# Four-layer audio tower: Mamba, product keys, mixtures of experts, attention

A Trainium2 kernel in raw Bass, and a series of changes to it. Each change is traced through the code, then its result is given.

The kernel carries 4 sequences of 735 tokens by 64 features, each as `NT` = 6 tiles of 128 partitions, through a chain of stages, and each stage is one or more `nc.Block` bodies with one instruction stream per engine. Weights stay in SBUF, stage scratch comes from one arena through `take` and `free`, and PSUM is addressed by bank through `c.ps`. In `experts` the tensor engine writes hidden blocks into bank pairs of 0 to 3, the scalar engine activates them into the rotating `hid` buffers, a second matmul sums each expert into bank 4 or 5, and the vector engine weights the result into `acc`. Counting semaphores such as `h1`, `act_done`, `downed` and `yused` order these steps. `Fetch` spreads the product-key row gathers over the stages: the Pool queue fills four slots, the vector engine eats them, and `landed` and `used` order the two.

## The inputs

The reference program's inputs, by name, type and shape:

~~~text
x: float32 [4, 750, 64]
L0_tok_w_real: float32 [64, 64, 16]
L0_tok_w_imag: float32 [64, 64, 16]
L0_tok_phases: float32 [16]
L0_attn_f_in_w: float32 [256, 64]
L0_attn_f_conv_w: float32 [128, 4]
L0_attn_f_conv_b: float32 [128]
L0_attn_f_xproj_w: float32 [36, 128]
L0_attn_f_dt_w: float32 [128, 4]
L0_attn_f_dt_b: float32 [128]
L0_attn_f_A_log: float32 [128, 16]
L0_attn_f_D: float32 [128]
L0_attn_f_out_w: float32 [64, 128]
L0_attn_b_in_w: float32 [256, 64]
L0_attn_b_conv_w: float32 [128, 4]
L0_attn_b_conv_b: float32 [128]
L0_attn_b_xproj_w: float32 [36, 128]
L0_attn_b_dt_w: float32 [128, 4]
L0_attn_b_dt_b: float32 [128]
L0_attn_b_A_log: float32 [128, 16]
L0_attn_b_D: float32 [128]
L0_attn_b_out_w: float32 [64, 128]
L0_ffn_Wq_pk: float32 [64, 512]
L0_ffn_pk_keys: float32 [2, 64, 8, 32]
L0_ffn_Wq: float32 [64, 512]
L0_ffn_keys_table: float32 [32768, 64]
L0_ffn_values_table: float32 [32768, 64]
L0_ffn_Wo: float32 [512, 64]
L1_attn_A: float32 [64]
L1_attn_B: float32 [64, 64]
L1_attn_C: float32 [64, 64]
L1_attn_h0: float32 [64]
L1_ffn_gamma: float32 [64]
L1_ffn_beta: float32 [64]
L1_ffn_Wr: float32 [64, 8]
L1_ffn_br: float32 [8]
L1_ffn_W1: float32 [8, 64, 128]
L1_ffn_b1: float32 [8, 128]
L1_ffn_W2: float32 [8, 128, 64]
L1_ffn_b2: float32 [8, 64]
L2_attn_wq: float32 [1024, 64]
L2_attn_wkv: float32 [128, 64]
L2_attn_wo: float32 [64, 1024]
L2_attn_q_norm_w: float32 [64]
L2_attn_k_norm_w: float32 [64]
L2_ffn_gate_w: float32 [64, 8]
L2_ffn_gate_b: float32 [8]
L2_ffn_w1: float32 [8, 64, 256]
L2_ffn_b1: float32 [8, 256]
L2_ffn_w2: float32 [8, 256, 64]
L2_ffn_b2: float32 [8, 64]
L3_attn_Wqk: float32 [128, 64]
L3_attn_Wv: float32 [64, 64]
L3_attn_Wpos: float32 [8, 3]
L3_attn_bpos: float32 [8]
L3_attn_Wproj: float32 [64, 64]
L3_attn_bproj: float32 [64]
L3_attn_gating: float32 [8]
L3_ffn_gate_w: float32 [64, 8]
L3_ffn_gate_b: float32 [8]
L3_ffn_W1: float32 [8, 64, 128]
L3_ffn_b1: float32 [8, 128]
L3_ffn_W2: float32 [8, 128, 64]
L3_ffn_b2: float32 [8, 64]
~~~

## The kernel

This version passes the check below. Parts that the changes do not touch are left out, as marked.

~~~python
import numpy as np
import concourse.bass as bass
from concourse import mybir
from concourse.alu_op_type import AluOpType as ALU
ACT = mybir.ActivationFunctionType
AX = mybir.AxisListType
F32 = mybir.dt.float32
BF16 = mybir.dt.bfloat16
U32 = mybir.dt.uint32
I32 = mybir.dt.int32
P = 128
B = 4
S_IN = 750
TAPS = 16
T = S_IN - TAPS + 1
NT = -(-T // P)
TP = NT * P
TAIL = T - (NT - 1) * P
TW = 736
D = 64
XC = TP + TAPS + 1
LN_EPS = 1e-5
BIG = 3.0e38
FMAX = 3.4028235e38
DI, DS, DTR, DC = 128, 16, 4, 4
PH, NK, DK, TOPK = 8, 64, 32, 16
NKV = NK * NK
ROW = [TOPK // (a + 1) for a in range(TOPK)]
START = [sum(ROW[:a]) for a in range(TOPK)]
NCAND = sum(ROW)
GROUPS = [(a, ROW.count(ROW[a]), ROW[a]) for a in range(TOPK) if a == 0 or ROW[a] != ROW[a - 1]]
E = 8
CAP = -(-5 * B * T // (4 * E))
QH, WINDOW = 16, 128
RMS_EPS = 1.1920929e-07
GH, GD = 8, 8
SPLIT = 3
GK = SPLIT * 32
DOFF = (NT - 1) * P
DCOLS = DOFF + T
def weight_layout():
    w = {"ident": (P, P), "cos": (P, TP), "sin": (P, TP), "masks": (P, 2 * P), "blockones": (P, P),
         "ones": (P, P), "tri": (P, P), "iota": (P, 64), "headoff": (P, PH * TOPK), "valid": (P, NT),
         "bsel": (96, 32), "parts": (P, SPLIT)}
    for d in "fb":
        w |= {d + "_in": (D, 2 * DI), d + "_cw": (DI, DC), d + "_cb": (DI, 1), d + "_xp": (DI, DTR + 2 * DS),
              d + "_dtw": (DTR, DI), d + "_dtb": (DI, 1), d + "_alog": (DI, DS), d + "_D": (DI, 1), d + "_out": (DI, D)}
    w |= {"pk_wq": (D, PH * D), "pk_wo": (P, 4 * D)}
    w |= {"ssm_A": (D, 1), "ssm_h0": (D, 1), "ssm_B": (D, D), "ssm_C": (D, D)}
    w |= {"gamma": (P, D), "beta": (P, D)}
    for m, f in (("m1", 128), ("m2", 256), ("m3", 128)):
        w |= {m + "_g": (D + 1, E), m + "_w1": (D, E * f), m + "_b1": (P, E * f // P), m + "_w2": (P, E * f // P * D),
              m + "_b2": (P, E * D)}
    w |= {"wa_q": (D, QH * D), "wa_qs": (D, QH * D), "wa_k": (D, P), "wa_ks": (D, P), "wa_v": (D, D),
          "wa_qn": (P, 1), "wa_kn": (P, 1), "wa_o": (P, QH * D * D // P)}
    w |= {"ga_q": (D, D), "ga_k": (D, D), "ga_v": (D, D), "ga_wpos": (P, GH * 3), "ga_bpos": (P, GH),
          "ga_g": (P, GH), "ga_o": (D, D), "ga_ob": (P, D)}
    return w
def setup_layout():
    return {"cv_r": (P, TAPS // 2 * D), "cv_i": (P, TAPS // 2 * D), "cv_ph": (P, TAPS // 2),
            "pk_q": (DK, 2 * PH * D), "pk_k": (DK, 2 * PH * NK)}
def columns(layout):
    at, place = 0, {}
    for name, (rows, cols) in layout.items():
        place[name] = (rows, at, cols)
        at += cols
    return place, at
class Core:
    def __init__(self, nc):
        self.nc = nc
        self.place, total = columns(weight_layout())
        self.w = nc.alloc_sbuf_tensor("weights", [P, total], F32)
        self.ps = nc.alloc_psum_tensor("psum", [P, 8, 512], F32)
        self.kept = {}
        self.last = None
        def sb(name, shape, dt=F32):
            return nc.alloc_sbuf_tensor(name, shape, dt)
# ... lines 78 to 105 left out
    def W(self, name):
        rows, at, cols = self.place[name]
        return self.w[0:rows, at:at + cols]
    def take(self, cols, rows=P, dt=F32):
        at = self.at
        self.at += cols
        assert self.at <= ARENA, (self.at, ARENA)
        v = self.arena[0:rows, at:at + cols]
        return v if dt == F32 else v.bitcast(dt)
    def free(self, at=0):
        self.at = at
    def sems(self, stage, names):
        if stage not in self.kept:
            self.kept[stage] = [self.nc.alloc_semaphore(f"{stage}_{n}") for n in names]
        return self.kept[stage]
    def clear(self, pool, *stages):
        for s in stages:
            if s and self.kept[s]:
                pool.sem_clear(range(self.kept[s][0].num, self.kept[s][-1].num + 1))
ARENA = 12224
def one(b):
    return bass.ds(b, 1)
HALF = TOPK // 2
SLOTS = 4
LEAD = 2
class Fetch:
    def __init__(self, c):
        self.c = c
        self.rows = [c.nc.alloc_sbuf_tensor(f"fetched_{s}", [P, HALF, 2 * D], F32) for s in range(SLOTS)]
        self.part = c.nc.alloc_sbuf_tensor("fetched_sum", [P, 2 * D], F32)
        self.landed = [c.nc.alloc_semaphore(f"rows_landed_{s}") for s in range(SLOTS)]
        self.used, self.chain = c.nc.alloc_semaphore("rows_used"), c.nc.alloc_semaphore("rows_chain")
        self.total = 2 * NT * PH
        self.eaten = 0
        self.active = False
    def start(self, table, every):
        self.table, self.active, self.every = table, True, every
        self.started = self.eaten = self.links = 0
        self.credit = 0.0
    def limit(self):
        return min(self.total, self.eaten + LEAD) * HALF if self.active else 0
    def issue(self, pool, upto, most=1 << 30):
        c = self.c
        while self.active and self.started < upto and most:
            f, k = divmod(self.started, HALF)
            s = f % SLOTS
            if f >= SLOTS and k == 0:
                pool.wait_ge(self.used, f - SLOTS + 1)
            n = f // 2 * TOPK + f % 2 * HALF + k
            pool.indirect_dma_start(self.rows[s][:, k, :], None, self.table,
                                    bass.IndirectOffsetOnAxis(ap=c.idx[:, n:n + 1], axis=0)).then_inc(self.landed[s], 16)
            self.started += 1
            most -= 1
# ... lines 159 to 165 left out
    def link(self, dve, ins):
        self.links += 1
        ins.then_inc(self.chain, 1)
        dve.wait_ge(self.chain, self.links)
# ... lines 170 to 188 left out
            def _(dve):
                while self.eaten < self.total:
                    self.eat(dve)
            @block.gpsimd
            def _(pool):
                c.clear(pool, c.last)
                self.issue(pool, self.total * HALF)
                for s in range(SLOTS):
                    pool.wait_ge(self.landed[s], 16 * HALF * (self.total // SLOTS))
        with c.nc.Block() as block:
            @block.gpsimd
            def _(pool):
                pool.dma_reset(range(self.landed[0].num, self.landed[-1].num + 1))
                pool.sem_clear(range(self.landed[0].num, self.chain.num + 1))
        c.last = None
        self.active = False
def linker(eng, sem, start=0):
    n = [start]
    def link(ins):
        n[0] += 1
        ins.then_inc(sem, 1)
        eng.wait_ge(sem, n[0])
    return link
def bc(ap, shape, axis):
    return ap.unsqueeze(axis).to_broadcast(shape)
def setup(c, weights, raw):
    nc = c.nc
    place, total = columns(setup_layout())
# ... lines 217 to 224 left out
    with nc.Block() as block:
        @block.sync
        def _(sp):
            sp.dma_start(rw[:, :], raw).then_inc(loaded, 16)
            sp.dma_start(c.w[:, :], weights).then_inc(loaded, 16)
        @block.scalar
        def _(act):
            act.wait_ge(loaded, 32)
            for k, d in enumerate("fb"):
                act.activation(c.An[:, k, :], c.W(d + "_alog"), ACT.Exp).then_inc(anz, 1)
            act.activation(c.sg[:, :], c.W("ga_g"), ACT.Sigmoid).then_inc(gz, 1)
            act.wait_ge(trig, 1)
            act.activation(tr[2], tr[0], ACT.Sin, scale=TWO_PI).then_inc(trig, 1)
            act.activation(tr[3], tr[1], ACT.Sin, scale=TWO_PI).then_inc(trig, 1)
# ... lines 239 to 270 left out
        def _(pe):
            pe.wait_ge(loaded, 32)
            for n in range(2 * PH):
                last = pe.matmul(c.ps[0:D, n // PH, n % PH * NK:(n % PH + 1) * NK], R("pk_q")[:, n * D:(n + 1) * D],
                                 R("pk_k")[:, n * NK:(n + 1) * NK], start=True, stop=True)
            last.then_inc(folded, 1)
    c.last = "setup"
TWO_PI = 6.283185307179586
ROUND = 12582912.0
# ... lines 280 to 286 left out
        def _(sp):
            sp.dma_start(xT[:, 0:XC - 1], x[bass.ds(b * P, P), :]).then_inc(loaded, 16)
        @block.tensor
        def _(pe):
            pe.wait_ge(loaded, 16)
            for i in range(NT):
                for m in range(TAPS // 2):
                    last = pe.matmul(c.ps[:, 0, i * D:(i + 1) * D], xT[:, i * P + 2 * m:(i + 1) * P + 2 * m],
                                     c.convw[:, m, :], start=(m == 0), stop=(m == TAPS // 2 - 1))
            last.then_inc(made, 1)
        @block.vector
        def _(dve):
            c.fetch.hook(dve, 8)
            c.fetch.hook(dve, 8)
            dve.wait_ge(made, 1)
            nc.vector.tensor_copy(c.h[:, :, :].rearrange("p t d -> p (t d)"), c.ps[:, 0, 0:NT * D])
        @block.gpsimd
        def _(pool):
            c.clear(pool, c.last)
            c.fetch.issue(pool, c.fetch.limit())
    c.last = "conv"
def norm(c, src, affine=None, stage="ln"):
# ... lines 309 to 313 left out
    with nc.Block() as block:
        @block.vector
        def _(dve):
# ... lines 317 to 325 left out
            if affine:
                link(nc.vector.tensor_tensor(c.y[:, :, :], c.y[:, :, :], bc(r, full, 2), ALU.mult))
                link(nc.vector.tensor_tensor(c.y[:, :, :], c.y[:, :, :], bc(affine[0], full, 1), ALU.mult))
                nc.vector.tensor_tensor(c.y[:, :, :], c.y[:, :, :], bc(affine[1], full, 1), ALU.add).then_inc(normed, 1)
            else:
                nc.vector.tensor_tensor(c.y[:, :, :], c.y[:, :, :], bc(r, full, 2), ALU.mult).then_inc(normed, 1)
            c.fetch.hook(dve, 5)
        @block.tensor
        def _(pe):
            pe.wait_ge(normed, 1)
            for i in range(NT):
                last = pe.transpose(c.ps[0:D, i // 4, i % 4 * P:(i % 4 + 1) * P], c.y[:, i, :], c.W("ident"))
                if i in (3, NT - 1):
                    last.then_inc(turned, 1)
        @block.scalar
        def _(act):
            act.wait_ge(var, 1)
            nc.scalar.activation(std, v, ACT.Sqrt).then_inc(root, 1)
            for k, (lo, hi) in enumerate(((0, 4), (4, NT))):
                act.wait_ge(turned, k + 1)
                nc.scalar.activation(c.yT[0:D, lo * P:hi * P], c.ps[0:D, k, 0:(hi - lo) * P], ACT.Copy)
        @block.gpsimd
        def _(pool):
            c.clear(pool, c.last)
            c.fetch.issue(pool, c.fetch.limit())
    c.last = stage
def mamba(c):
    nc = c.nc
    c.free()
    H = TW // 2
# ... lines 356 to 377 left out
    with nc.Block() as block:
# ... lines 379 to 503 left out
        def _(pool):
            c.clear(pool, c.last)
            nc.gpsimd.memset(xin[:, 0:DC - 1], 0.0).then_inc(padded, 1)
            for k in range(2):
                nc.gpsimd.memset(yd[k][:, TW:TP], 0.0).then_inc(padded, 1)
            for k, d in enumerate("fb"):
                c.fetch.issue(pool, sums[k * DS][0])
# ... lines 511 to 523 left out
def topk(c, b):
# ... lines 525 to 561 left out
    with nc.Block() as block:
        @block.tensor
        def _(pe):
            for i in range(NT):
                if i >= 2:
                    pe.wait_ge(copied, i - 1)
                for s in range(2):
                    last = pe.matmul(c.ps[:, i % 2 * 2 + s, :], c.yT[0:D, i * P:(i + 1) * P],
                                     c.fold[:, s, :, :].rearrange("p h k -> p (h k)"), start=True, stop=True)
                last.then_inc(scored, 1)
# ... lines 572 to 585 left out
        def _(dve):
            link = linker(dve, chain)
            nc.vector.tensor_copy(c.hall[:, one(b), :], c.h[:, :, :].rearrange("p t d -> p (t d)").unsqueeze(1))
            for i in range(NT):
# ... lines 590 to 609 left out
                nc.vector.tensor_tensor(shifted, best, best[:, :, 0:1].to_broadcast([P, PH, TOPK]),
                                        ALU.subtract).then_inc(shift, 1)
                link(nc.vector.tensor_copy(posf, pos))
                iota = c.W("iota")[:, 0:NCAND]
                HH = PH // 2
# ... lines 615 to 629 left out
        def _(pool):
            c.clear(pool, c.last)
            c.fetch.issue(pool, c.fetch.limit())
    c.last = "topk"
def pk_project(c, kv, q, kT):
# ... lines 635 to 637 left out
    with nc.Block() as block:
        @block.tensor
        def _(pe):
            u = 0
            for hp in range(PH // 2):
                for s in range(2):
                    if u >= 4:
                        pe.wait_ge(copied, u - 3)
                    pe.matmul(c.ps[:, u % 4, 0:TP // 2], c.W("pk_wq")[:, hp * P:(hp + 1) * P],
                              c.yT[0:D, s * TP // 2:(s + 1) * TP // 2], start=True, stop=True).then_inc(made, 1)
                    u += 1
            for hp in range(PH // 2):
# ... lines 650 to 657 left out
        def _(act):
            for u in range(n_units):
                act.wait_ge(made, u + 1)
                hp, s = u % 8 // 2, u % 2
                dst = (q[:, s * NT // 2:(s + 1) * NT // 2, hp, :] if u < 8 else
                       kT[:, hp, s * TP // 2:(s + 1) * TP // 2].rearrange("p (t n) -> p t n", n=P))
                nc.scalar.activation(dst, c.ps[:, u % 4, 0:TP // 2].rearrange("p (t n) -> p t n", n=P), ACT.Copy,
                                     scale=(float(D) ** -0.5 if u < 8 else 1.0)).then_inc(copied, 1)
        @block.vector
        def _(dve):
            nc.vector.tensor_copy(c.pv[:, :, :], c.kv[:, :, 1, :])
        @block.gpsimd
        def _(pool):
            c.clear(pool, c.last)
            c.fetch.issue(pool, c.fetch.limit())
    c.last = "pkp"
def attention(c, heads, span, q, k, v, dv, out, masks=None, rowscale=None, finish=None, pos=None):
# ... lines 675 to 714 left out
    with nc.Block() as block:
        @block.tensor
        def _(pe):
# ... lines 718 to 756 left out
            def turn_back(j):
                pe.wait_ge(lift, j + 1)
                for g in range(heads // per):
                    last = pe.transpose(O(j)[:, g * P:(g + 1) * P], lifted[:, g * P:(g + 1) * P], c.W("ident"))
                last.then_inc(back, 1)
            if not pos:
                scores(0)
# ... lines 764 to 793 left out
        def _(act):
            def lift_sums(j):
                act.wait_ge(summed, of[(j + 1) * heads - 1][-1] + 1)
                if j:
                    act.wait_ge(back, j)
                nc.scalar.activation(lifted, O(j), ACT.Copy).then_inc(lift, 1)
            def line(u):
# ... lines 801 to 828 left out
        def _(dve):
            link = linker(dve, chain)
            def end_tile(j):
                dve.wait_ge(back, j + 1)
                z = zs[:, j * heads:(j + 1) * heads]
                link(nc.vector.reciprocal(rz, z))
                if finish:
                    finish(j, z, rz, O(j), link).then_inc(normed, 1)
                else:
                    nc.vector.tensor_tensor(out[:, j, :].rearrange("p (h d) -> p h d", h=heads),
                                            O(j).rearrange("p (h d) -> p h d", h=heads),
                                            bc(rz, [P, heads, dv], 2), ALU.mult).then_inc(normed, 1)
            for u, (j, h) in enumerate(units):
                w = cols(j)
# ... lines 843 to 853 left out
                else:
                    nc.vector.tensor_reduce(nb[:, u:u + 1], src, AX.X, ALU.max, negate=True).then_inc(biased, 1)
                if u:
                    for n in of[u - 1]:
# ... lines 858 to 867 left out
        def _(pool):
            c.clear(pool, c.last)
            c.fetch.issue(pool, c.fetch.limit())
    c.last = "attention"
    c.free(at)
def project(c, src, weight, chunks, bias=None):
# ... lines 874 to 882 left out
    with nc.Block() as block:
# ... lines 884 to 903 left out
        def _(act):
            for n, (i, a, b) in enumerate(groups):
                act.wait_ge(tready, n + 1)
                if n >= 2:
                    act.wait_ge(done, n - 1)
                nc.scalar.activation(turned[n % 2][0:width, 0:(b - a) * P], c.ps[0:width, n % 2, 0:(b - a) * P],
                                     ACT.Copy).then_inc(copied, 1)
        @block.vector
        def _(dve):
            link = linker(dve, chain)
            if bias is not None:
                link(nc.vector.tensor_tensor(c.h[:, :, :], c.h[:, :, :], bc(bias, [P, NT, D], 1), ALU.add))
            for _ in groups:
                c.fetch.hook(dve, 1.6)
            dve.wait_ge(done, len(groups))
            hf = c.h[:, :, :].rearrange("p t d -> p (t d)")
            nc.vector.tensor_tensor(hf, hf, c.ps[:, 7, 0:NT * D], ALU.add)
        @block.gpsimd
        def _(pool):
            c.clear(pool, c.last)
            c.fetch.issue(pool, c.fetch.limit())
    c.last = "project"
    c.free(at)
def ssm(c):
# ... lines 928 to 931 left out
    with nc.Block() as block:
# ... lines 933 to 957 left out
        def _(pool):
            c.clear(pool, c.last)
            nc.gpsimd.memset(st[:, TW:TP], 0.0).then_inc(zero, 1)
            c.fetch.issue(pool, c.fetch.limit())
    c.last = "ssm"
def experts(c, m, kind, func, nf):
    nc = c.nc
    c.free()
    HB = TP // 2
    lg, ex, eq0, eq1, cw, t8 = (c.take(NT * E).rearrange("p (t e) -> p t e", e=E) for _ in range(6))
    top = c.take(NT * 8).rearrange("p (t e) -> p t e", e=8)
    topi = c.take(NT * 8, dt=U32).rearrange("p (t e) -> p t e", e=8)
    topf = c.take(NT * 8).rearrange("p (t e) -> p t e", e=8)
    s1, s2, s3, s4 = (c.take(NT) for _ in range(4))
    run = c.take(NT * E).rearrange("p (t e) -> p t e", e=E)
    hid = [c.take(TP) for _ in range(4)]
    acc = c.take(NT * D).rearrange("p (t d) -> p t d", d=D)
    tmp = c.take(NT * D).rearrange("p (t d) -> p t d", d=D)
    good = c.take(NT * D, dt=U32).rearrange("p (t d) -> p t d", d=D)
    lim = c.take(NT * D).rearrange("p (t d) -> p t d", d=D)
    chain, gated, h1, act_done, downed, yused, sh, exd, hot, counted = c.sems(
        m, ["chain", "gated", "h1", "act", "down", "y_used", "shifted", "exp", "hot", "counted"])
    full8, fullD = [P, NT, E], [P, NT, D]
    steps = [(e, f) for e in range(E) for f in range(nf)]
    F = nf * P
    with nc.Block() as block:
        @block.tensor
        def _(pe):
            for i in range(NT):
                last = pe.matmul(c.ps[:, 7, i * E:(i + 1) * E], c.yT[:, i * P:(i + 1) * P], c.W(m + "_g"),
                                 start=True, stop=True)
            last.then_inc(gated, 1)
            def down(e):
                pe.wait_ge(act_done, nf * (e + 1))
                if e >= 2:
                    pe.wait_ge(yused, e - 1)
                for i in range(NT):
                    for f in range(nf):
                        w2 = c.W(m + "_w2")[:, (f * E + e) * D:(f * E + e + 1) * D]
                        last = pe.matmul(c.ps[:, 4 + e % 2, i * D:(i + 1) * D],
                                         hid[(e * nf + f) % 4][:, i * P:(i + 1) * P], w2, start=(f == 0),
                                         stop=(f == nf - 1))
                last.then_inc(downed, 1)
            for n, (e, f) in enumerate(steps):
                if n >= 2:
                    pe.wait_ge(act_done, n - 1)
                for s in range(2):
                    last = pe.matmul(c.ps[:, n % 2 * 2 + s, 0:HB],
                                     c.W(m + "_w1")[:, e * F + f * P:e * F + (f + 1) * P],
                                     c.yT[0:D, s * HB:(s + 1) * HB], start=True, stop=True)
                last.then_inc(h1, 1)
                if n == 1 and kind == "capacity":
                    pe.wait_ge(hot, 1)
                    flat = eq0.rearrange("p t e -> p (t e)")
                    pe.matmul(c.ps[:, 6, 0:NT * E], c.W("tri"), flat, start=True, stop=True)
                    pe.matmul(c.ps[:, 6, 64:64 + NT * E], c.W("ones"), flat, start=True, stop=True).then_inc(counted, 1)
                if f == nf - 1 and e:
                    down(e - 1)
            down(E - 1)
        @block.scalar
        def _(act):
            act.wait_ge(sh, 1)
            if kind == "top2_logits":
                nc.scalar.activation(s2, s1, ACT.Exp).then_inc(exd, 1)
            else:
                nc.scalar.activation(ex, t8, ACT.Exp).then_inc(exd, 1)
            for n, (e, f) in enumerate(steps):
                act.wait_ge(h1, n + 1)
                if n >= 4:
                    act.wait_ge(downed, (n - 4) // nf + 1)
                b1 = c.W(m + "_b1")[:, f * E + e:f * E + e + 1]
                nc.scalar.activation(hid[n % 4].rearrange("p (s n) -> p s n", s=2),
                                     c.ps[:, n % 2 * 2:n % 2 * 2 + 2, 0:HB], func, bias=b1).then_inc(act_done, 1)
        @block.vector
        def _(dve):
            link = linker(dve, chain)
            dve.wait_ge(gated, 1)
            iota = bc(c.W("iota")[:, 0:E], full8, 1)
            link(nc.vector.tensor_copy(lg.rearrange("p t e -> p (t e)"), c.ps[:, 7, 0:NT * E]))
            if kind == "top2_logits":
                ranked = lg
            else:
                link(nc.vector.tensor_reduce(s1, lg, AX.X, ALU.max))
                nc.vector.tensor_tensor(t8, lg, bc(s1, full8, 2), ALU.subtract).then_inc(sh, 1)
                dve.wait_ge(exd, 1)
                link(nc.vector.reduce_sum(s2, ex, AX.X))
                link(nc.vector.reciprocal(s3, s2))
                link(nc.vector.tensor_tensor(lg, ex, bc(s3, full8, 2), ALU.mult))
                ranked = lg
            for i in range(NT):
# ... lines 1048 to 1052 left out
            link(nc.vector.tensor_copy(topf, topi))
            link(nc.vector.tensor_tensor(eq0, iota, bc(topf[:, :, 0], full8, 2), ALU.is_equal))
            if kind == "capacity":
                nc.vector.tensor_tensor(eq0, eq0, bc(c.W("valid"), full8, 2), ALU.mult).then_inc(hot, 1)
                dve.wait_ge(counted, 1)
                for i in range(NT):
# ... lines 1059 to 1067 left out
                link(nc.vector.tensor_tensor(s3, s2, top[:, :, 0], ALU.mult))
                link(nc.vector.tensor_tensor(cw, eq0, bc(s3, full8, 2), ALU.mult))
            else:
                link(nc.vector.tensor_tensor(eq1, iota, bc(topf[:, :, 1], full8, 2), ALU.is_equal))
                if kind == "top2_logits":
                    nc.vector.tensor_tensor(s1, top[:, :, 1], top[:, :, 0], ALU.subtract).then_inc(sh, 1)
                    dve.wait_ge(exd, 1)
                    link(nc.vector.tensor_scalar(s3, s2, 1.0, None, ALU.add))
                    link(nc.vector.reciprocal(s4, s3))
                    link(nc.vector.tensor_tensor(s3, s2, s4, ALU.mult))
                    w0, w1 = s4, s3
                else:
                    w0, w1 = top[:, :, 0], top[:, :, 1]
                link(nc.vector.tensor_tensor(eq0, eq0, bc(w0, full8, 2), ALU.mult))
                link(nc.vector.tensor_tensor(eq1, eq1, bc(w1, full8, 2), ALU.mult))
                link(nc.vector.tensor_tensor(cw, eq0, eq1, ALU.add))
            for e in range(E):
                dve.wait_ge(downed, e + 1)
                ye = c.ps[:, 4 + e % 2, 0:NT * D].rearrange("p (t d) -> p t d", d=D)
                dst = tmp if e else acc
                b2 = bc(c.W(m + "_b2")[:, e * D:(e + 1) * D], fullD, 1)
                nc.vector.tensor_tensor(dst, ye, b2, ALU.add).then_inc(yused, 1)
                dve.wait_ge(yused, e + 1)
                link(nc.vector.tensor_tensor(dst, dst, bc(cw[:, :, e], fullD, 2), ALU.mult))
                if e:
                    link(nc.vector.tensor_tensor(acc, acc, tmp, ALU.add))
                c.fetch.hook(dve, 6.5 * nf)
            if kind == "capacity":
                nc.vector.memset(lim, 1.0e4)
                link(nc.vector.memset(tmp, 0.0))
                link(nc.vector.tensor_tensor(good, acc, acc, ALU.is_equal))
                link(nc.vector.copy_predicated(tmp, good, acc))
                link(nc.vector.tensor_scalar(good, acc, FMAX, None, ALU.is_gt))
                link(nc.vector.copy_predicated(tmp, good, lim))
                nc.vector.memset(lim, -1.0e4)
                link(nc.vector.tensor_scalar(good, acc, -FMAX, None, ALU.is_lt))
# ... lines 1104 to 1109 left out
        def _(pool):
            c.clear(pool, c.last)
            c.fetch.issue(pool, c.fetch.limit())
    c.last = m
def rotary(c, q, kT, v, rs):
    nc = c.nc
    at = c.at
    HB = TP // 2
    tmp, sq = ([c.take(HB).rearrange("p (t n) -> p t n", n=P) for _ in range(2)] for _ in range(2))
# ... lines 1119 to 1123 left out
    NQ = QH // 2
    def halves(v):
        return v.rearrange("p (t n) -> p t n", n=P)
    def dst(hp, s):
        t = slice(s * NT // 2, (s + 1) * NT // 2)
        return q[:, t, hp, :] if hp < NQ else halves(kT)[:, t, :]
    with nc.Block() as block:
        @block.tensor
        def _(pe):
# ... lines 1133 to 1147 left out
            for u, (hp, s) in enumerate(units):
# ... lines 1149 to 1153 left out
                pe.matmul(c.ps[:, 2 * (u % 3), 0:HB], wq, x, start=True, stop=True)
                pe.matmul(c.ps[:, 2 * (u % 3) + 1, 0:HB], ws, x, start=True, stop=True).then_inc(made, 1)
                if u >= 2 and units[u - 2][0] < NQ:
                    squares(u - 2)
            pe.wait_ge(prod, 2 * len(units))
            for u in range(len(units) - 2, len(units)):
                squares(u)
        @block.scalar
        def _(act):
            act.wait_ge(vready, 1)
            nc.scalar.activation(v.rearrange("p t d -> p (t d)"), c.ps[:, 7, 0:NT * D], ACT.Copy)
            for u, (hp, s) in enumerate(units):
                act.wait_ge(rot, u + 1)
                if u >= 2:
                    act.wait_ge(normq, u - 1)
                nc.scalar.activation(sq[u % 2], dst(hp, s), ACT.Square).then_inc(sqd, 1)
            act.wait_ge(summed, 1)
            nc.scalar.activation(rs, ssq, ACT.Sqrt).then_inc(root, 1)
# ... lines 1172 to 1174 left out
        def _(dve):
            link = linker(dve, chain)
            for u, (hp, s) in enumerate(units):
# ... lines 1178 to 1182 left out
                dve.wait_ge(prod, 2 * u + 2)
                nc.vector.tensor_tensor(dst(hp, s), dst(hp, s), tmp[u % 2], ALU.add).then_inc(rot, 1)
                c.fetch.hook(dve, 4.0)
            dve.wait_ge(normq, len(units))
            nc.vector.tensor_scalar(ssq, c.ps[:, 6, 0:NT * QH], 1.0 / D, RMS_EPS, ALU.mult, ALU.add).then_inc(summed, 1)
            nc.vector.tensor_scalar(rk.rearrange("p (s n) -> p s n", s=2), c.ps[:, 0:2, 0:HB], 1.0 / D, RMS_EPS,
# ... lines 1189 to 1195 left out
        def _(pool):
            c.clear(pool, c.last)
            c.fetch.issue(pool, c.fetch.limit())
            c.fetch.issue(pool, c.fetch.limit())
# ... lines 1200 to 1206 left out
        def _(pe):
            for i in range(NT):
                last = pe.matmul(c.ps[:, 0, i * D:(i + 1) * D], c.yT[0:D, i * P:(i + 1) * P], c.W("ga_v"),
                                 start=True, stop=True)
            last.then_inc(made, 1)
        @block.vector
        def _(dve):
            nc.vector.tensor_copy(c.hall[:, one(b), :], c.h[:, :, :].rearrange("p t d -> p (t d)").unsqueeze(1))
            dve.wait_ge(made, 1)
            nc.vector.tensor_copy(c.vall[:, :, :, one(b), :].rearrange("p t h b d -> p (t h) (b d)"),
                                  c.ps[:, 0, 0:NT * D].rearrange("p (n d) -> p n d", d=GD))
        @block.gpsimd
        def _(pool):
            c.clear(pool, c.last)
            c.fetch.issue(pool, c.fetch.limit())
    c.last = "gv"
class Distances:
    def __init__(self, c, dist, dist2, bias):
        self.c, self.t, self.t2, self.bias = c, dist, dist2, bias
    def dist(self, j):
        return self.t[:, DOFF - j * P:DOFF - j * P + T]
    def dist2(self, j):
        return self.t2[:, DOFF - j * P:DOFF - j * P + T]
    def w0(self, h):
        return self.c.W("ga_wpos")[:, 3 * h:3 * h + 1]
    def w2(self, h):
        return self.c.W("ga_wpos")[:, 3 * h + 2:3 * h + 3]
    def b(self, h):
        return self.bias[:, h:h + 1]
def positional(c, dist):
    nc = c.nc
    c.free()
# ... lines 1239 to 1242 left out
    with nc.Block() as block:
        @block.sync
        def _(sp):
            sp.dma_start(t, dist).then_inc(loaded, 16)
        @block.vector
        def _(dve):
# ... lines 1249 to 1259 left out
        def _(pool):
            c.clear(pool, c.last)
            c.fetch.issue(pool, c.fetch.limit())
    c.last = "dist"
    def finish(j, z, rz, o, link):
        link(nc.vector.tensor_tensor(a, rz, c.sg[:, :], ALU.mult))
        link(nc.vector.tensor_tensor(c.poss[:, j, :], a, z, ALU.mult))
        shape = [P, GH, B, GD]
        return nc.vector.tensor_tensor(c.poso[:, :, j, :].rearrange("p b (h d) -> p h b d", h=GH),
                                       o.rearrange("p (h b d) -> p h b d", h=GH, b=B),
                                       a.unsqueeze(2).unsqueeze(3).to_broadcast(shape), ALU.mult)
# ... lines 1271 to 1277 left out
        def _(dve):
            nc.vector.tensor_copy(c.h[:, :, :].rearrange("p t d -> p (t d)").unsqueeze(1), c.hall[:, one(b), :])
            nc.vector.tensor_copy(pcur.rearrange("p t d -> p (t d)"),
                                  c.poso[:, one(b), :, :].rearrange("p b t d -> p (b t d)"))
            nc.vector.memset(v, 0.0)
        @block.gpsimd
        def _(pool):
            c.clear(pool, c.last, *also_clear)
            c.fetch.issue(pool, c.fetch.limit())
    c.last = None
def gated_project(c, q, k, v):
# ... lines 1289 to 1291 left out
    HB = TP // 2
# ... lines 1293 to 1305 left out
    with nc.Block() as block:
# ... lines 1307 to 1320 left out
        def _(act):
            def parts(u):
# ... lines 1323 to 1328 left out
                else:
                    nc.scalar.activation(k[:, h, :], a1[u // 2 % 2], ACT.Copy, scale=mask[0]).then_inc(second, 1)
                nc.scalar.activation(a2[u % 2], r[u % 3], ACT.Copy).then_inc(second, 1)
            act.wait_ge(made, 1)
            nc.scalar.activation(v.rearrange("p t (h r) -> p (t h) r", r=32)[:, :, 0:GD],
                                 c.ps[:, 6, 0:NT * D].rearrange("p (n d) -> p n d", d=GD), ACT.Copy)
            for u, (h, s) in enumerate(units):
                act.wait_ge(made, u + 2)
                if s and u >= 4:
                    act.wait_ge(whole, u - 3)
                nc.scalar.activation(halves(one_part(u)), X(u), ACT.Copy, scale=scale[s]).then_inc(first, 1)
                if u:
                    parts(u - 1)
            parts(len(units) - 1)
        @block.vector
        def _(dve):
            link = linker(dve, chain)
            def join(u):
                h, s = units[u]
                dve.wait_ge(second, 2 * u + 2)
                if s == 0:
                    nc.vector.tensor_tensor(q[64:96, h, :], r[u % 3][64:96, :], a2[u % 2][64:96, :],
                                            ALU.subtract).then_inc(whole, 1)
                else:
                    kh = k[:, h, :]
                    link(nc.vector.tensor_tensor(a3, r[u % 3], a2[u % 2], ALU.subtract))
                    link(nc.vector.scalar_tensor_tensor(out=kh, in0=a2[u % 2], scalar=mask[1], in1=kh,
                                                        op0=ALU.mult, op1=ALU.add))
                    nc.vector.scalar_tensor_tensor(out=kh, in0=a3, scalar=mask[2], in1=kh,
                                                   op0=ALU.mult, op1=ALU.add).then_inc(whole, 1)
            for u, (h, s) in enumerate(units):
                dve.wait_ge(first, u + 1)
                if u >= 3:
                    dve.wait_ge(whole, u - 2)
                nc.vector.scalar_tensor_tensor(out=halves(r[u % 3]), in0=X(u), scalar=scale[s],
                                               in1=halves(one_part(u)), op0=ALU.mult, op1=ALU.subtract).then_inc(rest, 1)
                if u:
                    join(u - 1)
            join(len(units) - 1)
        @block.gpsimd
        def _(pool):
            c.clear(pool, c.last)
    c.last = "gp"
    c.free(at)
def store(c, out, b):
    nc = c.nc
    (stored,) = c.sems("store", ["stored"])
    full = (NT - 1) * P
    with nc.Block() as block:
        @block.sync
        def _(sp):
            o = out[one(b), 0:full, :].rearrange("b (t p) d -> p (b t) d", p=P)
            sp.dma_start(o, c.h[:, 0:NT - 1, :]).then_inc(stored, 16)
            sp.dma_start(out[one(b), full:T, :].rearrange("b p d -> (b p) d"), c.h[0:TAIL, NT - 1, :]).then_inc(stored, 16)
            sp.wait_ge(stored, 32)
        @block.gpsimd
        def _(pool):
            c.clear(pool, c.last)
            c.fetch.issue(pool, c.fetch.limit())
    c.last = "store"
def swap(c, rows=None, load=None):
# ... lines 1390 to 1392 left out
        def _(dve):
            if load is not None:
                nc.vector.tensor_copy(c.h[:, :, :].rearrange("p t d -> p (t d)").unsqueeze(1), c.hall[:, one(load), :])
            if rows is not None:
                nc.vector.tensor_copy(c.idx[:, :].unsqueeze(1), c.idx_next[:, one(rows), :])
                nc.vector.tensor_copy(c.wgt[:, :].unsqueeze(1), c.wgt_next[:, one(rows), :])
        @block.gpsimd
        def _(pool):
            c.clear(pool, c.last)
    c.last = None
def front(c, x, b):
    conv(c, x, b)
    norm(c, c.h[:, :, :])
    mamba(c)
    norm(c, c.h[:, :, :])
    topk(c, b)
def back(c, b, fetch=None):
    half = lambda h: slice(h % 2 * D, h % 2 * D + D)
    def shared(heads):
# ... lines 1412 to 1431 left out
    norm(c, c.h[:, :, :])
    c.free()
    wq, wo = shared(QH)
    wk = c.take(TP)
    wv = c.take(NT * D).rearrange("p (t d) -> p t d", d=D)
    rs = c.take(NT * QH)
    rotary(c, wq, wk, wv, rs)
    attention(c, QH, lambda j: (max(j - 1, 0), j + 1),
              lambda h, j: wq[half(h), j, h // 2, :],
              lambda h, lo, hi: wk[half(h), lo:hi],
              lambda h, t: wv[0:min(P, T - t * P), t, :], D, wo,
              masks=lambda j: [(0, 2 * P, c.masksb[:, 0:2 * P])] if j else [(0, P, c.masksb[:, P:2 * P])],
              rowscale=lambda h, j: rs[:, j * QH + h:j * QH + h + 1])
    project(c, wo, lambda m: c.W("wa_o")[:, m * D:(m + 1) * D], QH * D // P)
    norm(c, c.h[:, :, :])
    experts(c, "m2", "capacity", ACT.Relu, 2)
    norm(c, c.h[:, :, :])
    gated_value(c, b)
def audio_tower(nc, x, weights, raw, dist, table, out):
    c = Core(nc)
    setup(c, weights, raw)
    gather = lambda every: c.fetch.start(table, every)
    front(c, x, 0)
    swap(c, rows=0)
    gather(7.8)
    front(c, x, 1)
    front(c, x, 2)
    c.fetch.finish()
    swap(c, rows=1, load=0)
    back(c, 0, fetch=lambda: gather(6.8))
    front(c, x, 3)
    c.fetch.finish()
    with nc.Fori(2, B) as b:
        swap(c, rows=b - 2, load=b - 1)
        back(c, b - 1, fetch=lambda: gather(5.4))
        c.fetch.finish()
    swap(c, load=B - 1)
    back(c, B - 1)
    positional(c, dist)
    with nc.Fori(0, B) as b:
        c.free()
        halfway = B * NT * D
        q, k = (a[0:GK, at:at + GH * TP // 2].bitcast(BF16).rearrange("p (h n) -> p h n", h=GH) for a, at in (
            (c.pv[:, :, :].rearrange("p t n -> p (t n)"), 0),
            (c.kv[:, :, :, :].rearrange("p t s n -> p (t s n)"), halfway)))
        v = c.take(NT * GH * 32).rearrange("p (t n) -> p t n", t=NT)
        o = c.take(NT * D).rearrange("p (t d) -> p t d", d=D)
        pcur = c.take(NT * D).rearrange("p (t d) -> p t d", d=D)
        part, wsum, rsum = c.take(GH), c.take(GH), c.take(GH)
        at = c.at
        c.sems("store", ["stored"])
        gated_load(c, b, pcur, v, ("store",))
        norm(c, c.h[:, :, :])
        gated_project(c, q, k, v)
        def finish(j, z, rz, sums, link):
            shape = [P, GH, GD]
            oj = o[:, j, :].rearrange("p (h d) -> p h d", h=GH)
            link(nc.vector.tensor_tensor(part, rz, c.omg[:, :], ALU.mult))
            link(nc.vector.tensor_tensor(wsum, part, z, ALU.mult))
            link(nc.vector.tensor_tensor(wsum, wsum, c.poss[:, j, :], ALU.add))
            link(nc.vector.reciprocal(rsum, wsum))
            link(nc.vector.tensor_tensor(oj, sums.rearrange("p (h r) -> p h r", h=GH)[:, :, 0:GD], bc(part, shape, 2), ALU.mult))
            link(nc.vector.tensor_tensor(o[:, j, :], o[:, j, :], pcur[:, j, :], ALU.add))
            return nc.vector.tensor_tensor(oj, oj, bc(rsum, shape, 2), ALU.mult)
# ... lines 1496 to 1503 left out
def shape_constants():
# ... lines 1505 to 1514 left out
    return {
        "ident": np.eye(P), "cos": np.tile(np.repeat(cos, 2, axis=0), (2, 1)), "sin": np.tile(sgn, (2, 1)),
# ... lines 1517 to 1522 left out
def packed(layout, parts):
    place, total = columns(layout)
    a = np.zeros((P, total), np.float32)
    for name, (rows, at, cols) in place.items():
        a[0:rows, at:at + cols] = np.asarray(parts[name], np.float32).reshape(rows, cols)
    return a
def lay_out(n):
    w = shape_constants()
    col = lambda a: np.asarray(a).reshape(-1, 1)
    wide = lambda a: np.broadcast_to(np.asarray(a).reshape(1, -1), (P, np.asarray(a).size))
    for d in "fb":
        g = lambda s: np.asarray(n[f"L0_attn_{d}_{s}"])
# ... lines 1535 to 1537 left out
        w |= {d + "_in": in_w.T, d + "_cw": g("conv_w"), d + "_cb": col(g("conv_b")), d + "_xp": g("xproj_w").T,
              d + "_dtw": g("dt_w").T, d + "_dtb": col(g("dt_b")), d + "_alog": g("A_log"), d + "_D": col(g("D")),
              d + "_out": out_w.T}
    rows128 = lambda a: a.reshape(-1, P, a.shape[1]).transpose(1, 0, 2).reshape(P, -1)
    w |= {"pk_wq": n["L0_ffn_Wq"], "pk_wo": rows128(np.asarray(n["L0_ffn_Wo"]))}
    w |= {"ssm_A": col(n["L1_attn_A"]), "ssm_h0": col(n["L1_attn_h0"]), "ssm_B": n["L1_attn_B"], "ssm_C": n["L1_attn_C"]}
    w |= {"gamma": wide(n["L1_ffn_gamma"]), "beta": wide(n["L1_ffn_beta"])}
    for m, pre, names in (("m1", "L1_ffn_", ("Wr", "br", "W1", "b1", "W2", "b2")),
                          ("m2", "L2_ffn_", ("gate_w", "gate_b", "w1", "b1", "w2", "b2")),
                          ("m3", "L3_ffn_", ("gate_w", "gate_b", "W1", "b1", "W2", "b2"))):
        gw, gb, w1, b1, w2, b2 = (np.asarray(n[pre + s]) for s in names)
        f = w1.shape[2]
        w |= {m + "_g": np.concatenate([gw, gb[None]]), m + "_w1": w1.transpose(1, 0, 2),
              m + "_b1": b1.reshape(E, f // P, P).transpose(2, 1, 0),
              m + "_w2": w2.reshape(E, f // P, P, D).transpose(2, 1, 0, 3), m + "_b2": wide(b2)}
    wq, wkv, wo = (np.asarray(n["L2_attn_" + s]) for s in ("wq", "wkv", "wo"))
    swap = lambda a: a.reshape(-1, 2, D)[:, ::-1].reshape(-1, D)
    twice = lambda a: np.concatenate([a, a])
    wk, wv = wkv[:D], wkv[D:]
    w |= {"wa_q": wq.T, "wa_qs": swap(wq).T, "wa_k": twice(wk).T, "wa_ks": twice(swap(wk)).T, "wa_v": wv.T,
          "wa_qn": col(twice(np.asarray(n["L2_attn_q_norm_w"]))), "wa_kn": col(twice(np.asarray(n["L2_attn_k_norm_w"]))),
          "wa_o": rows128(wo.T)}
    wqk = np.asarray(n["L3_attn_Wqk"])
    w |= {"ga_q": wqk[:D].T, "ga_k": wqk[D:].T, "ga_v": np.asarray(n["L3_attn_Wv"]).T,
          "ga_wpos": wide(n["L3_attn_Wpos"]), "ga_bpos": wide(n["L3_attn_bpos"]), "ga_g": wide(n["L3_attn_gating"]),
          "ga_o": np.asarray(n["L3_attn_Wproj"]).T, "ga_ob": wide(n["L3_attn_bproj"])}
    taps = lambda a: np.asarray(a).reshape(D, D, TAPS // 2, 2).transpose(3, 1, 2, 0)
    ph = np.asarray(n["L0_tok_phases"]).reshape(TAPS // 2, 2)
    pq = np.asarray(n["L0_ffn_Wq_pk"]).reshape(D, 2 * PH, DK).transpose(2, 1, 0)
    pk = np.asarray(n["L0_ffn_pk_keys"]).transpose(3, 0, 2, 1)
    raw = {"cv_r": taps(n["L0_tok_w_real"]), "cv_i": taps(n["L0_tok_w_imag"]), "cv_ph": np.repeat(ph.T, D, axis=0),
           "pk_q": pq, "pk_k": pk}
    x = np.asarray(n["x"])
    xp = np.zeros((B, 2, D, XC - 1), np.float32)
    xp[:, 0, :, :S_IN] = x.transpose(0, 2, 1)
    xp[:, 1, :, :S_IN - 1] = x.transpose(0, 2, 1)[:, :, 1:]
    dist = (np.arange(DCOLS)[None, :] - DOFF - np.arange(P)[:, None]).astype(np.float32)
    table = np.concatenate([np.asarray(n["L0_ffn_keys_table"]), np.asarray(n["L0_ffn_values_table"])], axis=1)
    return {"x": xp.reshape(B * P, XC - 1), "weights": packed(weight_layout(), w), "raw": packed(setup_layout(), raw),
            "dist": dist, "table": table}
def kernel(**inputs):
    import concourse.bacc as bacc
# ... lines 1580 to 1582 left out
    args = [nc.dram_tensor(k, a.shape, mybir.dt.from_np(a.dtype), kind="ExternalInput").ap() for k, a in arrays.items()]
    out = nc.dram_tensor("out_dram", (B, T, D), F32, kind="ExternalOutput").ap()
# ... lines 1585 to 1588 left out
~~~

## The check

Each version is built for the chip and then run in the instruction-level simulator with its race detector on. The run must end, and the outputs must be finite and agree with the reference within bounds. A version can fail by a data race (a PSUM bank conflict among them), a semaphore race, a deadlock, NaN or inf, wrong values, a read of memory that it has not written, or a refusal by the build. The simulator fills memory that was never written with NaN and refuses most reads of bytes that still belong to an earlier tile.

## Change 1, to the kernel above

~~~diff
--- before.py
+++ after.py
@@ -970,7 +970,7 @@
     topf = c.take(NT * 8).rearrange("p (t e) -> p t e", e=8)
     s1, s2, s3, s4 = (c.take(NT) for _ in range(4))
     run = c.take(NT * E).rearrange("p (t e) -> p t e", e=E)
-    hid = [c.take(TP) for _ in range(4)]
+    hid = [c.take(TP) for _ in range(3)]
     acc = c.take(NT * D).rearrange("p (t d) -> p t d", d=D)
     tmp = c.take(NT * D).rearrange("p (t d) -> p t d", d=D)
     good = c.take(NT * D, dt=U32).rearrange("p (t d) -> p t d", d=D)
@@ -987,16 +987,16 @@
                 last = pe.matmul(c.ps[:, 7, i * E:(i + 1) * E], c.yT[:, i * P:(i + 1) * P], c.W(m + "_g"),
                                  start=True, stop=True)
             last.then_inc(gated, 1)
-            def down(e):
-                pe.wait_ge(act_done, nf * (e + 1))
-                if e >= 2:
+            def down(n):
+                e, f = steps[n]
+                pe.wait_ge(act_done, n + 1)
+                o = c.ps[:, 4 + e % 2, 0:NT * D]
+                if f == 0 and e >= 2:
                     pe.wait_ge(yused, e - 1)
+                w2 = c.W(m + "_w2")[:, (f * E + e) * D:(f * E + e + 1) * D]
                 for i in range(NT):
-                    for f in range(nf):
-                        w2 = c.W(m + "_w2")[:, (f * E + e) * D:(f * E + e + 1) * D]
-                        last = pe.matmul(c.ps[:, 4 + e % 2, i * D:(i + 1) * D],
-                                         hid[(e * nf + f) % 4][:, i * P:(i + 1) * P], w2, start=(f == 0),
-                                         stop=(f == nf - 1))
+                    last = pe.matmul(o[:, i * D:(i + 1) * D], hid[n % 3][:, i * P:(i + 1) * P], w2, start=(f == 0),
+                                     stop=(f == nf - 1), skip_group_check=True)
                 last.then_inc(downed, 1)
             for n, (e, f) in enumerate(steps):
                 if n >= 2:
@@ -1011,9 +1011,9 @@
                     flat = eq0.rearrange("p t e -> p (t e)")
                     pe.matmul(c.ps[:, 6, 0:NT * E], c.W("tri"), flat, start=True, stop=True)
                     pe.matmul(c.ps[:, 6, 64:64 + NT * E], c.W("ones"), flat, start=True, stop=True).then_inc(counted, 1)
-                if f == nf - 1 and e:
-                    down(e - 1)
-            down(E - 1)
+                if n:
+                    down(n - 1)
+            down(len(steps) - 1)
         @block.scalar
         def _(act):
             act.wait_ge(sh, 1)
@@ -1023,10 +1023,10 @@
                 nc.scalar.activation(ex, t8, ACT.Exp).then_inc(exd, 1)
             for n, (e, f) in enumerate(steps):
                 act.wait_ge(h1, n + 1)
-                if n >= 4:
-                    act.wait_ge(downed, (n - 4) // nf + 1)
+                if n >= 3:
+                    act.wait_ge(downed, n - 2)
                 b1 = c.W(m + "_b1")[:, f * E + e:f * E + e + 1]
-                nc.scalar.activation(hid[n % 4].rearrange("p (s n) -> p s n", s=2),
+                nc.scalar.activation(hid[n % 3].rearrange("p (s n) -> p s n", s=2),
                                      c.ps[:, n % 2 * 2:n % 2 * 2 + 2, 0:HB], func, bias=b1).then_inc(act_done, 1)
         @block.vector
         def _(dve):
@@ -1082,7 +1082,7 @@
                 link(nc.vector.tensor_tensor(eq1, eq1, bc(w1, full8, 2), ALU.mult))
                 link(nc.vector.tensor_tensor(cw, eq0, eq1, ALU.add))
             for e in range(E):
-                dve.wait_ge(downed, e + 1)
+                dve.wait_ge(downed, nf * (e + 1))
                 ye = c.ps[:, 4 + e % 2, 0:NT * D].rearrange("p (t d) -> p t d", d=D)
                 dst = tmp if e else acc
                 b2 = bc(c.W(m + "_b2")[:, e * D:(e + 1) * D], fullD, 1)
@@ -1447,23 +1447,23 @@
     experts(c, "m2", "capacity", ACT.Relu, 2)
     norm(c, c.h[:, :, :])
     gated_value(c, b)
-def audio_tower(nc, x, weights, raw, dist, table, out):
+def audio_tower(nc, x, weights, raw, dist, table, out, stop=99, dump=None):
     c = Core(nc)
     setup(c, weights, raw)
     gather = lambda every: c.fetch.start(table, every)
     front(c, x, 0)
     swap(c, rows=0)
-    gather(7.8)
+    gather(7.7)
     front(c, x, 1)
     front(c, x, 2)
     c.fetch.finish()
     swap(c, rows=1, load=0)
-    back(c, 0, fetch=lambda: gather(6.8))
+    back(c, 0, fetch=lambda: gather(8.6))
     front(c, x, 3)
     c.fetch.finish()
     with nc.Fori(2, B) as b:
         swap(c, rows=b - 2, load=b - 1)
-        back(c, b - 1, fetch=lambda: gather(5.4))
+        back(c, b - 1, fetch=lambda: gather(6.6))
         c.fetch.finish()
     swap(c, load=B - 1)
     back(c, B - 1)
~~~

The change cuts `hid` from four buffers to three, runs `down` once per step with all `NT` slices per `f`, recounts `downed`, and alters three `gather` values and `audio_tower`'s signature. Two things are to be checked: whether each `start=False` matmul at `f == 1` adds to the `f == 0` partial sum of its slice, and whether `act.wait_ge(downed, n - 2)` covers the last read of `hid[n % 3]`.

For one expert, `o` is columns 0 to 383 of bank `4 + e % 2`. At `f == 0` the loop `for i in range(NT):` issues six matmuls with `start=True`, each writing 64 columns on 128 partitions. The Trainium skill's PSUM page states that such a matmul clears the written bits of its whole 2 KiB bank on every quadrant it touches, and that a later matmul without the flag overwrites where the bit is clear. After the sixth, only columns 320 to 383 carry bits.

`experts(c, "m2", "capacity", ACT.Relu, 2)` has `nf` = 2, so a call with `start=False` follows. It adds in slice 5 and overwrites slices 0 to 4: tokens 0 to 639 lose the products of 128 of the 256 hidden units, for every expert that `acc` collects.

Each `down` call increments `downed` once, so `act.wait_ge(downed, n - 2)` covers calls 0 to n - 3. The last reader of `hid[n % 3]` is `down(n - 3)`, so that reuse is ordered. The run ends without an error, with wrong sums.

Verdict: it gives wrong values.

Result: the version gave wrong values.

~~~text
output 0 (4, 735, 64): relative error 2.650e-02 (under 2e-2 is asked for); farthest at (1, 85, 21): -9.251486778259277 for -12.649304389953613
~~~

## Change 2, to the kernel above

This one passes the check and is taken as given; some later changes start from it.

~~~diff
--- before.py
+++ after.py
@@ -1447,23 +1447,23 @@
     experts(c, "m2", "capacity", ACT.Relu, 2)
     norm(c, c.h[:, :, :])
     gated_value(c, b)
-def audio_tower(nc, x, weights, raw, dist, table, out):
+def audio_tower(nc, x, weights, raw, dist, table, out, stop=99, dump=None):
     c = Core(nc)
     setup(c, weights, raw)
     gather = lambda every: c.fetch.start(table, every)
     front(c, x, 0)
     swap(c, rows=0)
-    gather(7.8)
+    gather(7.7)
     front(c, x, 1)
     front(c, x, 2)
     c.fetch.finish()
     swap(c, rows=1, load=0)
-    back(c, 0, fetch=lambda: gather(6.8))
+    back(c, 0, fetch=lambda: gather(8.3))
     front(c, x, 3)
     c.fetch.finish()
     with nc.Fori(2, B) as b:
         swap(c, rows=b - 2, load=b - 1)
-        back(c, b - 1, fetch=lambda: gather(5.4))
+        back(c, b - 1, fetch=lambda: gather(6.2))
         c.fetch.finish()
     swap(c, load=B - 1)
     back(c, B - 1)
~~~

## Change 3, on top of change 2

~~~diff
--- before.py
+++ after.py
@@ -50,7 +50,7 @@
     w |= {"gamma": (P, D), "beta": (P, D)}
     for m, f in (("m1", 128), ("m2", 256), ("m3", 128)):
         w |= {m + "_g": (D + 1, E), m + "_w1": (D, E * f), m + "_b1": (P, E * f // P), m + "_w2": (P, E * f // P * D),
-              m + "_b2": (P, E * D)}
+              m + "_b2": (1, E * D)}
     w |= {"wa_q": (D, QH * D), "wa_qs": (D, QH * D), "wa_k": (D, P), "wa_ks": (D, P), "wa_v": (D, D),
           "wa_qn": (P, 1), "wa_kn": (P, 1), "wa_o": (P, QH * D * D // P)}
     w |= {"ga_q": (D, D), "ga_k": (D, D), "ga_v": (D, D), "ga_wpos": (P, GH * 3), "ga_bpos": (P, GH),
@@ -970,7 +970,7 @@
     topf = c.take(NT * 8).rearrange("p (t e) -> p t e", e=8)
     s1, s2, s3, s4 = (c.take(NT) for _ in range(4))
     run = c.take(NT * E).rearrange("p (t e) -> p t e", e=E)
-    hid = [c.take(TP) for _ in range(4)]
+    hid = [c.take(TP) for _ in range(3)]
     acc = c.take(NT * D).rearrange("p (t d) -> p t d", d=D)
     tmp = c.take(NT * D).rearrange("p (t d) -> p t d", d=D)
     good = c.take(NT * D, dt=U32).rearrange("p (t d) -> p t d", d=D)
@@ -987,16 +987,20 @@
                 last = pe.matmul(c.ps[:, 7, i * E:(i + 1) * E], c.yT[:, i * P:(i + 1) * P], c.W(m + "_g"),
                                  start=True, stop=True)
             last.then_inc(gated, 1)
-            def down(e):
-                pe.wait_ge(act_done, nf * (e + 1))
-                if e >= 2:
-                    pe.wait_ge(yused, e - 1)
+            def down(n):
+                e, f = steps[n]
+                pe.wait_ge(act_done, n + 1)
+                o = c.ps[:, 4 + e % 2, 0:NT * D]
+                if f == 0:
+                    if e >= 2:
+                        pe.wait_ge(yused, e - 1)
+                    b2 = c.W(m + "_b2")[:, e * D:(e + 1) * D]
+                    pe.matmul(o.rearrange("p (t d) -> p t d", d=D), c.W("ones")[0:1, :], bc(b2, [1, NT, D], 1),
+                              start=True, stop=True, skip_group_check=True)
+                w2 = c.W(m + "_w2")[:, (f * E + e) * D:(f * E + e + 1) * D]
                 for i in range(NT):
-                    for f in range(nf):
-                        w2 = c.W(m + "_w2")[:, (f * E + e) * D:(f * E + e + 1) * D]
-                        last = pe.matmul(c.ps[:, 4 + e % 2, i * D:(i + 1) * D],
-                                         hid[(e * nf + f) % 4][:, i * P:(i + 1) * P], w2, start=(f == 0),
-                                         stop=(f == nf - 1))
+                    last = pe.matmul(o[:, i * D:(i + 1) * D], hid[n % 3][:, i * P:(i + 1) * P], w2, start=False,
+                                     stop=True, skip_group_check=True)
                 last.then_inc(downed, 1)
             for n, (e, f) in enumerate(steps):
                 if n >= 2:
@@ -1011,9 +1015,9 @@
                     flat = eq0.rearrange("p t e -> p (t e)")
                     pe.matmul(c.ps[:, 6, 0:NT * E], c.W("tri"), flat, start=True, stop=True)
                     pe.matmul(c.ps[:, 6, 64:64 + NT * E], c.W("ones"), flat, start=True, stop=True).then_inc(counted, 1)
-                if f == nf - 1 and e:
-                    down(e - 1)
-            down(E - 1)
+                if n:
+                    down(n - 1)
+            down(len(steps) - 1)
         @block.scalar
         def _(act):
             act.wait_ge(sh, 1)
@@ -1023,10 +1027,10 @@
                 nc.scalar.activation(ex, t8, ACT.Exp).then_inc(exd, 1)
             for n, (e, f) in enumerate(steps):
                 act.wait_ge(h1, n + 1)
-                if n >= 4:
-                    act.wait_ge(downed, (n - 4) // nf + 1)
+                if n >= 3:
+                    act.wait_ge(downed, n - 2)
                 b1 = c.W(m + "_b1")[:, f * E + e:f * E + e + 1]
-                nc.scalar.activation(hid[n % 4].rearrange("p (s n) -> p s n", s=2),
+                nc.scalar.activation(hid[n % 3].rearrange("p (s n) -> p s n", s=2),
                                      c.ps[:, n % 2 * 2:n % 2 * 2 + 2, 0:HB], func, bias=b1).then_inc(act_done, 1)
         @block.vector
         def _(dve):
@@ -1082,13 +1086,11 @@
                 link(nc.vector.tensor_tensor(eq1, eq1, bc(w1, full8, 2), ALU.mult))
                 link(nc.vector.tensor_tensor(cw, eq0, eq1, ALU.add))
             for e in range(E):
-                dve.wait_ge(downed, e + 1)
+                dve.wait_ge(downed, nf * (e + 1))
                 ye = c.ps[:, 4 + e % 2, 0:NT * D].rearrange("p (t d) -> p t d", d=D)
                 dst = tmp if e else acc
-                b2 = bc(c.W(m + "_b2")[:, e * D:(e + 1) * D], fullD, 1)
-                nc.vector.tensor_tensor(dst, ye, b2, ALU.add).then_inc(yused, 1)
+                nc.vector.tensor_tensor(dst, ye, bc(cw[:, :, e], fullD, 2), ALU.mult).then_inc(yused, 1)
                 dve.wait_ge(yused, e + 1)
-                link(nc.vector.tensor_tensor(dst, dst, bc(cw[:, :, e], fullD, 2), ALU.mult))
                 if e:
                     link(nc.vector.tensor_tensor(acc, acc, tmp, ALU.add))
                 c.fetch.hook(dve, 6.5 * nf)
@@ -1458,12 +1460,12 @@
     front(c, x, 2)
     c.fetch.finish()
     swap(c, rows=1, load=0)
-    back(c, 0, fetch=lambda: gather(8.3))
+    back(c, 0, fetch=lambda: gather(8.6))
     front(c, x, 3)
     c.fetch.finish()
     with nc.Fori(2, B) as b:
         swap(c, rows=b - 2, load=b - 1)
-        back(c, b - 1, fetch=lambda: gather(6.2))
+        back(c, b - 1, fetch=lambda: gather(6.6))
         c.fetch.finish()
     swap(c, load=B - 1)
     back(c, B - 1)
@@ -1549,7 +1551,7 @@
         f = w1.shape[2]
         w |= {m + "_g": np.concatenate([gw, gb[None]]), m + "_w1": w1.transpose(1, 0, 2),
               m + "_b1": b1.reshape(E, f // P, P).transpose(2, 1, 0),
-              m + "_w2": w2.reshape(E, f // P, P, D).transpose(2, 1, 0, 3), m + "_b2": wide(b2)}
+              m + "_w2": w2.reshape(E, f // P, P, D).transpose(2, 1, 0, 3), m + "_b2": b2.reshape(1, -1)}
     wq, wkv, wo = (np.asarray(n["L2_attn_" + s]) for s in ("wq", "wkv", "wo"))
     swap = lambda a: a.reshape(-1, 2, D)[:, ::-1].reshape(-1, D)
     twice = lambda a: np.concatenate([a, a])
~~~

The change adds `_b2` by a one-row matmul into PSUM instead of on the vector engine, runs `down` per step over three `hid` buffers, and alters two `gather` values. Two things are to be checked: whether the bias matmul leaves every column of `o` so that all later `start=False` matmuls add to it, and whether the `downed` counts order each reuse of `hid[n % 3]` after its last read.

Each expert's first matmul has `start=True`, the one-row `c.W("ones")[0:1, :]` as stationary operand and `bc(b2, [1, NT, D], 1)` as 384 moving columns. It writes all of `o` on 128 partitions, inside one bank of 512. By the Trainium skill's PSUM page it clears the bank's bits and sets those of the columns it writes, so the six `start=False` matmuls of every `f` find set bits and add. `pe.wait_ge(yused, e - 1)` keeps this clear behind the vector read of expert e - 2, which used the same bank. `b2.reshape(1, -1)` matches the layout `(1, E * D)`.

Each `down(n)` increments `downed` on its last matmul. Before writing `hid[n % 3]` the scalar engine waits for n - 2, calls 0 to n - 3, and `down(n - 3)` is the last reader. `down(n - 1)` needs activation n - 1, which needs the `h1` of step n - 1, issued before it, and `down(n - 4)`; its `yused` wait reaches back to expert e - 2, so nothing circles. The vector engine's last wait on `downed` in `m2` is 16, and there are 16 calls.

The `gather` values go into `self.every`; a refill still waits on `used`.

Verdict: it passes the check.

Result: the version passed the check.

## Change 4, on top of change 2

This one passes the check and is taken as given; later changes start from it.

~~~diff
--- before.py
+++ after.py
@@ -1368,8 +1368,8 @@
         @block.gpsimd
         def _(pool):
             c.clear(pool, c.last)
+            c.fetch.issue(pool, c.fetch.limit())
     c.last = "gp"
-    c.free(at)
 def store(c, out, b):
     nc = c.nc
     (stored,) = c.sems("store", ["stored"])
@@ -1458,7 +1458,7 @@
     front(c, x, 2)
     c.fetch.finish()
     swap(c, rows=1, load=0)
-    back(c, 0, fetch=lambda: gather(8.3))
+    back(c, 0, fetch=lambda: gather(8.6))
     front(c, x, 3)
     c.fetch.finish()
     with nc.Fori(2, B) as b:
~~~

## Change 5, on top of change 4

~~~diff
--- before.py
+++ after.py
@@ -1368,8 +1368,8 @@
         @block.gpsimd
         def _(pool):
             c.clear(pool, c.last)
-            c.fetch.issue(pool, c.fetch.limit())
     c.last = "gp"
+    c.free(at)
 def store(c, out, b):
     nc = c.nc
     (stored,) = c.sems("store", ["stored"])
@@ -1463,7 +1463,7 @@
     c.fetch.finish()
     with nc.Fori(2, B) as b:
         swap(c, rows=b - 2, load=b - 1)
-        back(c, b - 1, fetch=lambda: gather(6.2))
+        back(c, b - 1, fetch=lambda: gather(6.6))
         c.fetch.finish()
     swap(c, load=B - 1)
     back(c, B - 1)
~~~

The change takes `c.fetch.issue` out of `gated_project`, puts back `c.free(at)` at its end, and sets the loop's `gather` value to 6.6. Two things are to be checked: whether at 6.6 `finish` eats every remaining row before the loop's next `swap` rewrites `c.idx` and `c.wgt`, and whether the arena columns that `c.free(at)` releases hold nothing that a later stage still reads.

`finish` emits `self.eat(dve)` `while self.eaten < self.total`, up to 96 halves, and `self.issue(pool, self.total * HALF)` issues whatever is left of 768 rows. Its highest refill wait is 95 - 4 + 1 = 92 eats, fewer than the 96 emitted. The Pool then waits for `16 * HALF * (self.total // SLOTS)` = 3072 on each `landed[s]`, all 24 fills of 8 rows, so the gathers that take offsets from `c.idx` are over. At 6.6 the share issued and eaten before `finish` moves; the end count stays 96.

The next trip's `swap` writes `c.idx` and `c.wgt` in a later block. Blocks order engines: `experts` reads `c.yT` without a wait after `norm` wrote it without an increment, and the kernel above passes the race detector.

`gated_project` leaves its results in `q` and `k`, views of `c.pv` and `c.kv`, and in `v`, taken by the caller before the call. `r`, `a1`, `a2` and `a3` are last read by `parts(len(units) - 1)` and `join(len(units) - 1)`, both inside the block that precedes `c.free(at)`. The released columns hold nothing a later stage reads.

Verdict: it passes the check.

Result: the version passed the check.
